# A change to a kernel

A Trainium2 kernel in Tile for eight cores. Each change is traced through the code before it is run; then its result is given, and at the end why.

## The inputs

From the reference program:

~~~python
kernel_name = 'mk_metaformer_d1_conv_nchw384_r4_bbacc4'
~~~

The reference program's inputs, by name, type and shape, before any split over the cores:

~~~text
x: bfloat16 [4, 96, 56, 56]
L0_conv_xl: bfloat16 [1]
L0_conv_qkv_w: bfloat16 [288, 96]
L0_conv_proj_w: bfloat16 [96, 96]
L0_conv_proj_b: bfloat16 [96]
L0_ffn_gate_w: bfloat16 [96, 4]
L0_ffn_gate_b: bfloat16 [4]
L0_ffn_w1: bfloat16 [4, 96, 384]
L0_ffn_b1: bfloat16 [4, 384]
L0_ffn_w2: bfloat16 [4, 384, 96]
L0_ffn_b2: bfloat16 [4, 96]
~~~

## The kernel

This version passes the check below.

~~~python
import numpy as np
import ml_dtypes
import concourse.bass as bass
import concourse.tile as tile
from concourse import mybir
from concourse.libnrt import PhysicalAddress, ArmIdentity
from concourse.replica_groups import get_dma_mask_from_physical
F32 = mybir.dt.float32
BF16 = mybir.dt.bfloat16
ALU = mybir.AluOpType
ACT = mybir.ActivationFunctionType
AX = mybir.AxisListType
C = 96
NT = 14
P = 112
NW = 49
WARM = (6, 3, 14, 0, 10, 8, 0, 3, 3, 2)
def input_shard_spec():
    return {"x": (("core_a", "core_b"), None, "hbm", None)}
def _consts():
    cols = {}
    parts = []
    off = 0
    def add(name, a):
        nonlocal off
        full = np.zeros((128, a.shape[1]), np.float32)
        full[: a.shape[0]] = a
        cols[name] = (off, off + a.shape[1], a.shape[0])
        off += a.shape[1]
        parts.append(full)
    add("c96", 96.0 * np.eye(96) - 1.0)
    add("ident", np.eye(128))
    add("ones", np.ones((128, 1)))
    p = np.arange(P)
    j = (p % 56) // 8
    k = np.arange(27) % 9
    ok = (k[None, :] >= j[:, None]) & (k[None, :] <= j[:, None] + 2)
    add("p7", (j[:, None] == np.arange(7)[None, :]) / 64.0)
    cols["early"] = (0, off, 128)
    hd = np.arange(96) // 12
    add("hm", (hd[:, None] == np.arange(8)[None, :]).astype(np.float32))
    add("dg", (np.arange(52)[:, None] // 4 == np.arange(13)[None, :]).astype(np.float32))
    add("mask", np.tile(np.where(ok, 0.0, -1e30), (1, 14)))
    g = np.zeros((6, 9))
    g[1:6, 1:8] = 1
    add("ing", g.reshape(1, 54))
    return np.concatenate(parts, 1).astype(ml_dtypes.bfloat16), cols
def kernel(tc, ins, outs):
    nc = tc.nc
    out = outs[0]
    arr, cols = _consts()
    NCC = arr.shape[1]
    ctab = nc.inline_tensor(arr, name="consttab")
    x_d = ins["x"][0].rearrange("c h w -> c (h w)")
    by_logical = {ArmIdentity(q, n=128).logical: ArmIdentity(q, n=128).pa for q in range(128)}
    with tc.sbuf_pool(name="sb", bufs=1) as sb, tc.psum_pool(name="ps", bufs=1) as ps, (
        tc.manual_schedule(
            engines={
                mybir.EngineType.PE, mybir.EngineType.Activation, mybir.EngineType.DVE
            }
        )
    ):
        nc.scalar.preload_act_table_set("natural_log_exp_and_others")
        def bank(b, name, shape, dt=F32):
            return ps.tile(shape, dt, name=name, offset=2048 * b)
        wz = sb.tile([128, 512], BF16, name="wz")
        nc.vector.memset(wz[:], 0.0)
        def warm(n, cols=512, b=7):
            w = bank(b, "warm", [128, 512])
            for _ in range(n):
                nc.tensor.matmul(
                    w[:, 0:cols], wz[:, 0:128], wz[:, 0:cols], start=True, stop=True
                )
        warm(7)
        XN = sb.tile([C, 1568], BF16, name="XN")
        cst = sb.tile([128, NCC], BF16, name="cst")
        ne = cols["early"][1]
        nc.sync.dma_start(out=XN[:, 0:784], in_=x_d[:, 0:784])
        nc.scalar.dma_start(out=XN[:, 784:], in_=x_d[:, 784:])
        nc.sync.dma_start(out=cst[:, :ne], in_=ctab[:, 0:ne])
        nc.scalar.dma_start(out=cst[:, ne:], in_=ctab[:, ne:])
        def cc(name, rows=None):
            a, b, r = cols[name]
            return cst[: (rows or r), a:b]
        qkvw = sb.tile([C, 3, C], BF16, name="qkvw")
        qv = ins["L0_conv_qkv_w"].rearrange("(h s d) c -> s h d c", s=3, d=12)
        pw = sb.tile([C, C], BF16, name="pw")
        gwt = sb.tile([C, 4], BF16, name="gwt")
        pbt = sb.tile([C, 1], BF16, name="pbt")
        gbt = sb.tile([128, 4], BF16, name="gbt")
        nc.sync.dma_start(out=gwt[:], in_=ins["L0_ffn_gate_w"][:, :])
        for s in range(3):
            nc.sync.dma_start(out=qkvw[:, s, :], in_=qv[s])
        nc.sync.dma_start(out=pw[:], in_=ins["L0_conv_proj_w"][:, :])
        nc.sync.dma_start(out=pbt[:], in_=ins["L0_conv_proj_b"].rearrange("(c o) -> c o", o=1))
        nc.sync.dma_start(
            out=gbt[:],
            in_=ins["L0_ffn_gate_b"].rearrange("(o e) -> o e", o=1).broadcast_to([128, 4]),
        )
        W1 = sb.tile([C + 1, 4, 384], BF16, name="W1")
        nc.sync.dma_start(out=W1[0:C], in_=ins["L0_ffn_w1"].rearrange("e d h -> d e h"))
        nc.sync.dma_start(
            out=W1[C : C + 1], in_=ins["L0_ffn_b1"].rearrange("(o e) h -> o e h", o=1)
        )
        W2 = sb.tile([128, 4, 3, C], BF16, name="W2")
        for e in range(4):
            nc.sync.dma_start(
                out=W2[:, e], in_=ins["L0_ffn_w2"][e].rearrange("(k p) d -> p k d", p=128)
            )
        B2 = sb.tile([52, C], BF16, name="B2")
        nc.sync.dma_start(
            out=B2[:], in_=ins["L0_ffn_b2"][:, :].unsqueeze(0).broadcast_to([13, 4, C])
        )
        pid_sp = nc.sync.partition_id()
        pid_dve = nc.vector.partition_id()
        half = pid_dve % 2
        other = (pid_dve + 1) % 2
        def const(name, v):
            t = sb.tile([128, 1], F32, name=name)
            nc.vector.memset(t[:], v)
            return t
        eps1 = const("eps1", 1e-6)
        eps2 = const("eps2", 1e-5)
        sfp = sb.tile([C, 6, 9], BF16, name="sfp")
        nc.vector.memset(sfp[:], 0.0)
        XO = sb.tile([C, 1664], BF16, name="XO")
        AT = sb.tile([54, 1664], BF16, name="AT")
        sq2 = sb.tile([C, 1664], BF16, name="sq2")
        TT = sb.tile([C + 1, 1568], BF16, name="TT")
        for t in (XO, AT, sq2):
            nc.gpsimd.memset(t[:, 1568:], 0.0)
        Sown = sb.tile([C, 7, 2, 7], F32, name="Sown")
        nc.gpsimd.memset(Sown[:], 0.0)
        Srec = sb.tile([C, 7, 2, 7], F32, name="Srec")
        nc.gpsimd.memset(Srec[:, 0:2], 0.0)
        igt = sb.tile([C, 105], BF16, name="igt")
        nc.gpsimd.memset(igt[:, 104:105], 1.0)
        qm = sb.tile([C, 9, 36], BF16, name="qm")
        nc.gpsimd.memset(qm[:], 0.0)
        aT = sb.tile([NW, 8, 6, 9], BF16, name="aT")
        nc.gpsimd.memset(aT[:], 0.0)
        Ad = sb.tile([P, 4 * 225], BF16, name="Ad")
        nc.gpsimd.memset(Ad[:], 0.0)
        nc.gpsimd.tensor_copy(igt[:, 0:96], cc("ident")[:C, :C])
        nc.gpsimd.memset(TT[C : C + 1, :], 1.0)
        Wvm = sb.tile([C, 8, C], BF16, name="Wvm")
        nc.gpsimd.tensor_tensor(
            Wvm[:],
            qkvw[:, 2, :].unsqueeze(1).broadcast_to([C, 8, C]),
            cc("hm").unsqueeze(2).broadcast_to([C, 8, C]),
            ALU.mult,
        )
        def swap(recv, pairs):
            with tc.collective(
                replica_groups=[list(range(8))], shared_outs=[recv], sems=1,
                alternate_barrier_sems=True,
            ) as col:
                (sem,) = col.sems
                for arm in tc.SwitchCoreId([mybir.EngineType.Pool], n=128):
                    rank = arm.logical % 8
                    peer = by_logical[arm.logical - rank + (rank ^ 1)]
                    for to, of in pairs:
                        col.remote_dma(
                            to, of, remote_sem=sem, pid=peer.pnc, routing_id=peer.rid,
                            dma_engine_mask=get_dma_mask_from_physical(
                                arm.pa.phys, peer.phys
                            ),
                        )
                    n = bin(get_dma_mask_from_physical(peer.phys, arm.pa.phys)).count("1")
                    col.wait_inc(sem, n * len(pairs), acquire=[recv])
        GR = ((0, 448), (448, 896), (896, 1344), (1344, 1568))
        offs = (half * 1120, half * 224 + 448, other * 672 + 224, other * 1344)
        for (a, b), off in zip(GR, offs):
            nc.vector.tensor_copy(XO[:, a:b], XN[:, bass.ds(off, b - a)])
        xcs = sb.tile([P, NT, 97], BF16, name="xcs")
        rs = sb.tile([P, NT], F32, name="rs")
        lnv = sb.tile([P, NT], F32, name="lnv")
        prs = sb.tile([P, NT, 7], BF16, name="prs")
        pss = bank(5, "pss", [P, NT])
        psf = bank(6, "psf", [C, 28])
        def tiles(q):
            return range(4 * q, min(4 * q + 4, NT))
        def ssum(q, sq):
            for t, i in enumerate(tiles(q)):
                nc.tensor.matmul(
                    pss[:, i : i + 1], sq[:, t * P : (t + 1) * P], cc("ones")[:C, :],
                    start=True, stop=True,
                )
        sqs = []
        for q, (a, b) in enumerate(GR):
            n = (b - a) // P
            pxc = bank(q % 3, "pxc", [C, 512])[:, 0 : b - a]
            pxt = bank(3 + q % 2, "pxt", [P, 512])[:, 0 : 96 * n].rearrange(
                "p (t c) -> p t c", c=96
            )
            nc.tensor.matmul(pxc, cc("c96", C), XO[:, a:b], start=True, stop=True)
            for t, i in enumerate(tiles(q)):
                nc.tensor.matmul(
                    pxt[:, t, :], XO[:, i * P : (i + 1) * P], cc("c96", C),
                    start=True, stop=True,
                )
            sq = sb.tile([C, 448], BF16, name="sq", tag="sq", bufs=4)
            nc.scalar.activation(sq[:, : b - a], pxc, ACT.Square, scale=1.0 / 96.0)
            nc.vector.tensor_scalar(
                xcs[:, 4 * q : 4 * q + n, 0:96], pxt, 1.0 / 96.0, None, ALU.mult
            )
            if q:
                ssum(q - 1, sqs[-1])
            sqs.append(sq)
        pgc = bank(1, "pgc", [C, 4])
        nc.tensor.matmul(pgc[:], cc("c96", C), gwt[:], start=True, stop=True)
        psw = bank(2, "psw", [C, 2, C])
        for s in range(2):
            nc.tensor.matmul(
                psw[:, s, :], qkvw[:, s, :], cc("ident")[:C, :C], start=True, stop=True
            )
        ssum(3, sqs[3])
        nc.scalar.activation(lnv[:], pss[:], ACT.Ln, bias=eps1[:P], scale=1.0 / 96.0)
        nc.scalar.activation(rs[:], lnv[:], ACT.Exp, scale=-0.5)
        nc.scalar.activation(xcs[:, :, 96:97], lnv[:].unsqueeze(2), ACT.Exp, scale=0.5)
        nc.scalar.copy(igt[:, 96:100], pgc[:])
        wT = sb.tile([C, 2, C], BF16, name="wT")
        nc.scalar.copy(wT[:], psw[:])
        warm(WARM[0], 256)
        nc.vector.tensor_tensor(
            prs[:],
            cc("p7", P).unsqueeze(1).broadcast_to([P, NT, 7]),
            rs[:].unsqueeze(2).broadcast_to([P, NT, 7]),
            ALU.mult,
        )
        for q in (3, 2, 1, 0):
            for i in tiles(q):
                nc.tensor.matmul(
                    psf[:, 7 * q : 7 * q + 7], xcs[:, i, 0:96], prs[:, i, :],
                    start=(i == 12), stop=True, skip_group_check=True,
                )
        sfs = sb.tile([C, 2, 7], F32, name="sfs")
        sfr = sb.tile([C, 2, 7], F32, name="sfr")
        nc.vector.tensor_copy(sfs[:], psf[:, 14:28].rearrange("c (a b) -> c a b", b=7))
        swap(sfr[:], [(sfr[:], sfs[:])])
        nc.vector.tensor_copy(
            sfp[:, 1:4, 1:8], psf[:, 0:21].rearrange("c (a b) -> c a b", b=7)
        )
        nc.vector.tensor_tensor(igt[:, 100:104], pgc[:], igt[:, 96:100], ALU.subtract)
        rss = sb.tile([P, NT], F32, name="rss")
        nc.vector.tensor_scalar(rss[:], rs[:], float(C) ** -0.5, None, ALU.mult)
        WV = sb.tile([C, 8, 105], BF16, name="WV")
        warm(WARM[1], 256)
        NE = 105
        psp = bank(0, "psp", [C, NE])
        nc.tensor.matmul(psp[:], pw[:], igt[:], start=True, stop=True)
        psb = bank(1, "psb", [1, NE])
        nc.tensor.matmul(psb[:], pbt[:], igt[:], start=True, stop=True)
        pT = sb.tile([C, NE], BF16, name="pT")
        nc.scalar.copy(pT[:], psp[:])
        pbe = sb.tile([1, NE], BF16, name="pbe")
        nc.scalar.copy(pbe[:], psb[:])
        nc.vector.tensor_tensor(sfp[:, 4, 1:8], sfs[:, 1, :], sfr[:, 1, :], ALU.add)
        nc.vector.tensor_copy(sfp[:, 5, 1:8], sfr[:, 0, :])
        warm(WARM[9], 256)
        E = sb.tile([P, NT, 27], F32, name="E")
        sm = sb.tile([P, NT], F32, name="sm")
        rsum = sb.tile([P, NT], F32, name="rsum")
        Ars = sb.tile([P, NT, 27], BF16, name="Ars")
        w = sb.tile([P, NT], F32, name="w")
        mx = sb.tile([P, NT], F32, name="mx")
        HG = ((0, 7), (7, 14))
        pls = []
        for g, (t0, t1) in enumerate(HG):
            n = t1 - t0
            pl = bank(3 + g, "pl", [P, 512])[:, 0 : 27 * n]
            nc.tensor.matmul(
                pl, cc("ident")[:P, :P], cc("mask", P)[:, 0 : 27 * n],
                start=True, stop=True, skip_group_check=True,
            )
            pl3 = pl.rearrange("p (t k) -> p t k", k=27)
            for i in range(t0, t1):
                q = i // 4
                nc.tensor.matmul(
                    pl3[:, i - t0, :],
                    XO[:, i * P : (i + 1) * P],
                    sfp[:, q : q + 3, :].rearrange("c a b -> c (a b)"),
                    start=False, stop=True, skip_group_check=True,
                )
            pls.append(pl3)
        pwvs = []
        for g in range(2):
            pwv = bank((2, 0)[g], "pwv", [C, 4, NE])
            for h in range(4):
                nc.tensor.matmul(
                    pwv[:, h, :], Wvm[:, 4 * g + h, :], pT[:], start=True, stop=True
                )
            pwvs.append(pwv)
        warm(WARM[2], 256)
        d = sb.tile([P, NT, 27], F32, name="d")
        def b27(a):
            return a.unsqueeze(2).broadcast_to([P, 7, 27])
        for g, (t0, t1) in enumerate(HG):
            gs = slice(t0, t1)
            nc.vector.tensor_reduce(mx[:, gs], pls[g], AX.X, ALU.max)
            nc.vector.tensor_tensor(d[:, gs, :], pls[g], b27(mx[:, gs]), ALU.subtract)
            nc.vector.tensor_tensor(d[:, gs, :], d[:, gs, :], b27(rss[:, gs]), ALU.mult)
            nc.scalar.activation(E[:, gs, :], d[:, gs, :], ACT.Exp)
        g0, g1 = (slice(a, b) for a, b in HG)
        nc.vector.tensor_reduce(sm[:, g0], E[:, g0, :], AX.X, ALU.add)
        nc.vector.reciprocal(rsum[:, g0], sm[:, g0])
        nc.vector.tensor_reduce(sm[:, g1], E[:, g1, :], AX.X, ALU.add)
        nc.vector.tensor_tensor(w[:, g0], rsum[:, g0], rs[:, g0], ALU.mult)
        nc.vector.reciprocal(rsum[:, g1], sm[:, g1])
        nc.vector.tensor_tensor(Ars[:, g0, :], E[:, g0, :], b27(w[:, g0]), ALU.mult)
        nc.vector.tensor_tensor(w[:, g1], rsum[:, g1], rs[:, g1], ALU.mult)
        nc.vector.tensor_tensor(Ars[:, g1, :], E[:, g1, :], b27(w[:, g1]), ALU.mult)
        pSA = bank(5, "pSA", [C, 2, 64])
        for g, (t0, t1) in enumerate(HG):
            for v in range(2):
                for i in range(t0, t1):
                    q = i // 4
                    lhs = xcs[:, i, 0:96] if v == 0 else xcs[:, i, 96:97].broadcast_to([P, C])
                    nc.tensor.matmul(
                        pSA[:, v, 9 * q : 9 * q + 27], lhs, Ars[:, i, :],
                        start=(i == 0 and v == 0), stop=True, skip_group_check=True,
                    )
        for g in range(2):
            nc.scalar.copy(WV[:, 4 * g : 4 * g + 4, :], pwvs[g][:])
        band = Ad[:].rearrange("p (q y) -> p q y", y=225)[:, :, 0:216].rearrange(
            "p q (t k) -> p q t k", k=54
        )[:, :, :, 0:27]
        nc.vector.tensor_tensor(
            band[:, 0:3],
            E[:, 0:12, :].rearrange("p (q t) k -> p q t k", t=4),
            rsum[:, 0:12].rearrange("p (q t) -> p q t", t=4)
            .unsqueeze(3).broadcast_to([P, 3, 4, 27]),
            ALU.mult,
        )
        nc.vector.tensor_tensor(
            band[:, 3, 0:2],
            E[:, 12:14, :],
            rsum[:, 12:14].unsqueeze(2).broadcast_to([P, 2, 27]),
            ALU.mult,
        )
        inner = (
            pSA[:, :, 0:54].rearrange("c v (a b) -> c a v b", b=9)[:, 1:6, :, 1:8]
        )
        Ssend = sb.tile([C, 5, 2, 7], F32, name="Ssend")
        nc.vector.tensor_copy(Ssend[:, ::-1], inner)
        swap(Srec[:, 2:7], [(Srec[:, 2:7], Ssend[:])])
        nc.scalar.copy(Sown[:, 0:5, 0, :], inner[:, :, 0, :])
        nc.scalar.activation(Sown[:, 0:5, 1, :], inner[:, :, 1, :], ACT.Copy, bias=1e-12)
        B2blk = sb.tile([52, 13, C], BF16, name="B2blk")
        nc.gpsimd.tensor_tensor(
            B2blk[:],
            B2[:].unsqueeze(1).broadcast_to([52, 13, C]),
            cc("dg").unsqueeze(2).broadcast_to([52, 13, C]),
            ALU.mult,
        )
        for g in range(2):
            ptr = bank((6, 0)[g], "ptr", [54, 784], BF16)
            for t in range(7):
                i = 7 * g + t
                nc.tensor.transpose(
                    ptr[:, t * P : t * P + P], Ad[:, 54 * i : 54 * i + 54], cc("ident")[:P, :P]
                )
            if g == 0:
                nc.scalar.copy(AT[:, 0:784], ptr[:])
            else:
                nc.vector.tensor_copy(AT[:, 784:1568], ptr[:])
        warm(WARM[4], 256)
        St = sb.tile([C, 7, 2, 7], F32, name="St")
        nc.vector.tensor_tensor(St[:], Sown[:], Srec[:], ALU.add)
        ra = sb.tile([C, 7, 7], F32, name="ra")
        nc.vector.reciprocal(ra[:], St[:, :, 1, :])
        sft = sb.tile([C, 7, 7], BF16, name="sft")
        nc.vector.tensor_tensor(sft[:], St[:, :, 0, :], ra[:], ALU.mult)
        sfl = sft[:].rearrange("c a b -> c (a b)")
        pq = bank(1, "pq", [C, 35])
        pk = bank(2, "pk", [C, NW])
        nc.tensor.matmul(pq[:], wT[:, 0, :], sfl[:, 0:35], start=True, stop=True)
        nc.tensor.matmul(pk[:], wT[:, 1, :], sfl, start=True, stop=True)
        nc.vector.scalar_tensor_tensor(
            qm[:, 0:8, 0:35],
            pq[:].unsqueeze(1).broadcast_to([C, 8, 35]),
            12.0 ** -0.5,
            cc("hm").unsqueeze(2).broadcast_to([C, 8, 35]),
            ALU.mult, ALU.mult,
        )
        kb = sb.tile([C, NW], BF16, name="kb")
        nc.scalar.copy(kb[:], pk[:])
        VP8 = sb.tile([NW, 8, NE], BF16, name="VP8")
        for g in range(2):
            pvp = bank((3, 4)[g], "pvp", [NW, 4, NE])
            nc.tensor.matmul(
                pvp[:].rearrange("n h o -> n (h o)"), sfl,
                WV[:, 4 * g : 4 * g + 4, :].rearrange("c h o -> c (h o)"),
                start=True, stop=True,
            )
            nc.scalar.copy(VP8[:, 4 * g : 4 * g + 4, :], pvp[:])
        G = 108
        plg = bank(5, "plg", [G, 3, NW])
        for i in range(3):
            nc.tensor.matmul(
                plg[:, i, :], qm[:, 3 * i : 3 * i + 3, :].rearrange("c a b -> c (a b)"), kb[:],
                start=True, stop=True,
            )
        NTK = 13
        LCH = ((0, 512), (512, 1024), (1024, 1536), (1536, 1568))
        CH = ((0, 512), (512, 1024), (1024, 1344), (1344, 1568))
        TL = [(128 * t, 128) for t in range(10)] + [(1280, 64), (1344, 128), (1472, 96)]
        CT = ((0, 4), (4, 8), (8, 11), (11, 13))
        L = [bank((1, 2, 0)[k], f"L{k}", [C, 512]) for k in range(3)]
        sx = bank(6, "sx", [128, 512])
        pg = sx[:, 0:104].rearrange("p (t g) -> p t g", g=8)
        pxd = sx[:C, 128:160]
        pxs = [L[0][:], L[1][:], L[2][:], pxd]
        for k in range(3):
            a, b = LCH[k]
            nc.tensor.matmul(pxs[k], cc("c96", C), XO[:, a:b], start=True, stop=False)
        for t, (a, n) in enumerate(TL):
            nc.tensor.matmul(
                pg[:, t, :], XO[:, a : a + 128], igt[:, 96:104],
                start=(t == 0), stop=True, skip_group_check=True,
            )
        nc.tensor.matmul(
            pxd, cc("c96", C), XO[:, 1536:1568], start=False, stop=True, skip_group_check=True
        )
        warm(WARM[5], 256)
        amx = sb.tile([G, 3], F32, name="amx")
        nc.vector.tensor_reduce(amx[:], plg[:], AX.X, ALU.max, negate=True)
        ae = sb.tile([G, 3, NW], F32, name="ae")
        asm = sb.tile([G, 3], F32, name="asm")
        for i in range(3):
            nc.scalar.activation(
                ae[:, i, :], plg[:, i, :], ACT.Exp, bias=amx[:, i : i + 1],
                accum_out=asm[:, i : i + 1],
            )
        nc.vector.reciprocal(asm[:], asm[:])
        at = sb.tile([G, 3, NW], BF16, name="at")
        nc.vector.tensor_tensor(
            at[:], ae[:], asm[:].unsqueeze(2).broadcast_to([G, 3, NW]), ALU.mult
        )
        patA = bank(3, "patA", [NW, 2, G], BF16)
        patB = bank(4, "patB", [NW, G], BF16)
        for i in range(2):
            nc.tensor.transpose(patA[:, i, :], at[:, i, :], cc("ident")[:G, :G])
        nc.tensor.transpose(patB[:], at[:, 2, :], cc("ident")[:G, :G])
        def heads(a, n):
            return a.rearrange("n (h m) -> n h m", m=36)[:, 0:n, 0:35].rearrange(
                "n h (a b) -> n h a b", b=7
            )
        nc.vector.tensor_copy(
            aT[:, 0:6, 1:6, 1:8], heads(patA[:].rearrange("n g m -> n (g m)"), 6)
        )
        nc.scalar.copy(aT[:, 6:8, 1:6, 1:8], heads(patB[:], 2))
        ppo = bank(5, "ppo", [54, NE])
        nc.tensor.matmul(ppo[:], cc("ing"), pbe[:], start=True, stop=False)
        warm(WARM[6], 256)
        for h in (6, 7, 0, 1, 2, 3, 4, 5):
            nc.tensor.matmul(
                ppo[:], aT[:, h].rearrange("n a b -> n (a b)"), VP8[:, h, :],
                start=False, stop=(h == 5),
            )
        warm(WARM[7], 256)
        poc = sb.tile([54, C], BF16, name="poc")
        nc.vector.tensor_scalar(
            poc[:], ppo[:, 0:96], 96.0, ppo[:, 104:105], ALU.mult, ALU.subtract
        )
        po = sb.tile([54, NE], BF16, name="po")
        nc.scalar.copy(po[:], ppo[:])
        for k in (1, 0, 2):
            a, b = LCH[k]
            nc.tensor.matmul(pxs[k], poc[:], AT[:, a:b], start=False, stop=True)
        nc.tensor.matmul(
            pxd, poc[:], AT[:, 1536:1568], start=False, stop=True, skip_group_check=True
        )
        for t, (a, n) in enumerate(TL):
            nc.tensor.matmul(
                pg[:, t, :], AT[:, a : a + 128], po[:, 96:104],
                start=False, stop=True, skip_group_check=True,
            )
        x2c = sb.tile([C, 1568], BF16, name="x2c")
        def center(k):
            a, b = LCH[k]
            nc.vector.tensor_scalar(x2c[:, a:b], pxs[k], 1.0 / 96.0, None, ALU.mult)
        for k in (0, 2, 3):
            a, b = LCH[k]
            nc.scalar.activation(sq2[:, a:b], pxs[k], ACT.Square, scale=1.0 / 96.0)
        center(1)
        nc.vector.tensor_tensor(sq2[:, 512:1024], x2c[:, 512:1024], x2c[:, 512:1024], ALU.mult)
        center(0)
        center(3)
        px5 = bank(5, "px5", [128, 512])
        warm(6, 256)
        pss2 = px5[:, 0:NTK]
        for t in (0, 1, 2, 3, 4, 5, 6, 7, 8, 9, 10, 11, 12):
            a = TL[t][0]
            nc.tensor.matmul(
                pss2[:, t : t + 1], sq2[:, a : a + 128], cc("ones")[:C, :],
                start=True, stop=True,
            )
        ln2 = sb.tile([128, NTK], F32, name="ln2")
        nc.scalar.activation(ln2[:], pss2, ACT.Ln, bias=eps2[:], scale=1.0 / 96.0)
        rsb = sb.tile([128, NTK], BF16, name="rsb")
        nc.scalar.activation(rsb[:], ln2[:], ACT.Exp, scale=-0.5)
        rsn = sb.tile([128, NTK], F32, name="rsn")
        nc.scalar.activation(rsn[:], ln2[:], ACT.Exp, scale=-0.5)
        prb = [bank((3, 4, 7)[k], f"prb{k}", [C, 512]) for k in range(3)]
        prb.append(px5[:C, 64:96])
        warm(WARM[8], 256)
        for t, (a, n) in enumerate(TL):
            for k, (la, lb) in enumerate(LCH):
                lo, hi = max(a, la), min(a + n, lb)
                if lo < hi:
                    nc.tensor.matmul(
                        prb[k][:, lo - la : hi - la],
                        rsb[:, t : t + 1].broadcast_to([128, C]),
                        cc("ident")[:, lo - a : hi - a], start=True, stop=True,
                    )
        def t4(name):
            return sb.tile([128, NTK, 4], F32, name=name)
        def b14(a):
            return a.unsqueeze(2).broadcast_to([128, NTK, 4])
        def norm(k):
            a, b = LCH[k]
            nc.vector.tensor_tensor(TT[0:C, a:b], prb[k][:, : b - a], x2c[:, a:b], ALU.mult)
        g0 = t4("g0")
        nc.vector.tensor_copy(g0[:], pg[:, :, 0:4])
        center(2)
        g1 = t4("g1")
        nc.vector.tensor_tensor(g1[:], pg[:, :, 4:8], g0[:], ALU.add)
        nc.vector.scalar_tensor_tensor(
            g1[:], g1[:], 1.0 / 96.0, b14(rsn[:]), ALU.mult, ALU.mult
        )
        nc.vector.tensor_tensor(
            g1[:], g1[:], gbt[:].unsqueeze(1).broadcast_to([128, NTK, 4]), ALU.add
        )
        gm = sb.tile([128, NTK], F32, name="gm")
        nc.vector.tensor_reduce(gm[:], g1[:], AX.X, ALU.max)
        nc.vector.tensor_tensor(g1[:], g1[:], b14(gm[:]), ALU.subtract)
        norm(0)
        ge = t4("ge")
        nc.scalar.activation(ge[:], g1[:], ACT.Exp)
        M = t4("M")
        MT = sb.tile([52, 128], BF16, name="MT")
        g2 = t4("g2")
        nc.vector.tensor_scalar(g2[:], g1[:], 0.0, -1e30, ALU.is_ge, ALU.mult)
        nc.vector.tensor_tensor(g2[:], g2[:], g1[:], ALU.add)
        norm(1)
        nc.vector.tensor_reduce(gm[:], g2[:], AX.X, ALU.max)
        nc.vector.tensor_tensor(g2[:], g1[:], b14(gm[:]), ALU.is_ge)
        gz = sb.tile([128, NTK], F32, name="gz")
        nc.vector.tensor_reduce(gz[:], ge[:], AX.X, ALU.add)
        nc.vector.tensor_tensor(g2[:], g2[:], ge[:], ALU.mult)
        gs2 = sb.tile([128, NTK], F32, name="gs2")
        nc.vector.tensor_reduce(gs2[:], g2[:], AX.X, ALU.add)
        norm(3)
        nc.vector.scalar_tensor_tensor(gs2[:], gz[:], 1e-9, gs2[:], ALU.mult, ALU.add)
        nc.vector.reciprocal(gs2[:], gs2[:])
        nc.vector.tensor_tensor(M[:], g2[:], b14(gs2[:]), ALU.mult)
        norm(2)
        Mb = sb.tile([128, NTK, 4], BF16, name="Mb")
        nc.vector.tensor_copy(Mb[:], M[:])
        warm(0, 256)
        land = sb.tile([C, 8, 1344], BF16, name="land")
        land3 = sb.tile([C, 4, 2, 224], BF16, name="land3")
        osb = sb.tile([C, 1568], BF16, name="osb")
        small = [0]
        def sbank(name, shape, dt=F32):
            small[0] ^= 1
            return bank(6 + small[0], name, shape, dt)
        def gate_bias():
            pmt = sbank("pmt", [52, 128], BF16)
            nc.tensor.transpose(pmt[:], Mb[:].rearrange("p t e -> p (t e)"), cc("ident"))
            nc.vector.tensor_copy(MT[:], pmt[:])
        acc = {}
        def first_half(i, k, e):
            a, b = CH[k]
            n = b - a
            big = bank(3 * (i % 2), "big", [128, 3, 512])
            for j in range(3):
                nc.tensor.matmul(
                    big[:, j, 0:n], W1[:, e, j * 128 : (j + 1) * 128], TT[:, a:b],
                    start=True, stop=True,
                )
            h = sb.tile([128, 3, 512], BF16, name="h", tag="h", bufs=3)
            nc.scalar.activation(h[:, :, 0:n], big[:, :, 0:n], ACT.Gelu)
            return h
        def second_half(k, e, h):
            if e == 0:
                acc[k] = (
                    sb.tile([128, 4, C], F32, name="acc", tag="acc", bufs=2),
                    sb.tile([128, 4, C], BF16, name="accb", tag="accb", bufs=2),
                )
            ac, acb = acc[k]
            py = sbank("py", [128, 4, C])
            t0, t1 = CT[k]
            for t in range(t0, t1):
                a, m = TL[t]
                c0 = a - CH[k][0]
                for j in range(3):
                    nc.tensor.matmul(
                        py[:m, t - t0, :], h[:, j, c0 : c0 + m], W2[:, e, j, :],
                        start=(j == 0), stop=(j == 2),
                    )
            for t in range(t0, t1):
                m = TL[t][1]
                u = t - t0
                gcol = M[:m, t, e : e + 1]
                if e == 0:
                    nc.vector.tensor_scalar(ac[:m, u, :], py[:m, u, :], gcol, None, ALU.mult)
                else:
                    dst = acb if e == 3 else ac
                    nc.vector.scalar_tensor_tensor(
                        dst[:m, u, :], py[:m, u, :], gcol, ac[:m, u, :], ALU.mult, ALU.add
                    )
        def finish(k):
            a, b = CH[k]
            acb = acc[k][1]
            pf = sbank("pf", [C, 512])
            t0, t1 = CT[k]
            nc.tensor.matmul(
                pf[:, : b - a], po[:, 0:96], AT[:, a:b], start=True, stop=True,
                skip_group_check=True,
            )
            for t in range(t0, t1):
                m = TL[t][1]
                c0 = TL[t][0] - a
                nc.tensor.matmul(
                    pf[:, c0 : c0 + m], B2blk[:, t, :], MT[:, :m],
                    start=False, stop=True, skip_group_check=True,
                )
            for t in range(t0, t1):
                m = TL[t][1]
                c0 = TL[t][0] - a
                nc.tensor.matmul(
                    pf[:, c0 : c0 + m], acb[:m, t - t0, :], cc("ident")[:m, :m],
                    start=False, stop=True, skip_group_check=True,
                )
            nc.vector.tensor_tensor(osb[:, a:b], pf[:, : b - a], XO[:, a:b], ALU.add)
        steps = [(k, e) for k in range(4) for e in range(4)]
        hs = {}
        for i, (k, e) in enumerate(steps):
            hs[i] = first_half(i, k, e)
            if i >= 1:
                second_half(*steps[i - 1], hs[i - 1])
            if i == 2:
                gate_bias()
            if i >= 2 and steps[i - 2][1] == 3:
                finish(steps[i - 2][0])
        second_half(*steps[-1], hs[15])
        finish(3)
        with tc.collective(
            replica_groups=[list(range(8))], shared_outs=[land[:], land3[:]], sems=4
        ) as col:
            sems = col.sems
            for arm in tc.SwitchCoreId([mybir.EngineType.Pool], n=128):
                rank = arm.logical % 8
                base = arm.logical - rank
                dst = by_logical[base]
                if rank == 0:
                    col.wait_entry_barrier(synchronizes=[land[:], land3[:]])
                for g, (a, b) in enumerate(GR):
                    to = land[:, rank, a:b] if g < 3 else land3[:, rank // 2, rank % 2, :]
                    if rank == 0:
                        nc.gpsimd.tensor_copy(to, osb[:, a:b])
                        tot = sum(
                            bin(get_dma_mask_from_physical(
                                by_logical[base + q].phys, dst.phys)).count("1")
                            for q in range(1, 8)
                        )
                        col.wait_inc(
                            sems[g], tot, acquire=[land[:, :, a:b] if g < 3 else land3[:]]
                        )
                    else:
                        mask = get_dma_mask_from_physical(arm.pa.phys, dst.phys)
                        col.remote_dma(
                            to, osb[:, a:b],
                            remote_sem=sems[g], pid=dst.pnc, routing_id=dst.rid,
                            dma_engine_mask=mask,
                        )
            o = out.rearrange("i c h w -> c i (h w)")
            lv = land[:].rearrange("c (i h) t -> c i h t", h=2)
            for g, (a, b) in enumerate(GR[:3]):
                for hh in range(2):
                    d = a if hh == 0 else 3136 - b
                    nc.sync.dma_start(
                        out=o[:, :, d : d + b - a], in_=lv[:, :, hh, a:b], cond=(pid_sp == 0)
                    )
            nc.sync.dma_start(
                out=o[:, :, 1344:1792], in_=land3[:].rearrange("c i h t -> c i (h t)"),
                cond=(pid_sp == 0),
            )
~~~

## The check

Each version is built for the chip and then run in the instruction-level simulator with its race detector on. The run must end, and the outputs must be finite and agree with the reference within bounds. A version can fail by a data race, a semaphore race, a deadlock, NaN or inf, wrong values, a read of memory that it has not written, or a refusal by the build. The simulator fills memory that was never written with NaN and refuses most reads of bytes that still belong to an earlier tile. Tile gives a tile its slot at its first write; tiles of one tag take their slots in the order in which the code first writes them, while other ready work may be reordered; a deadlock over slots is found when the kernel is built.

## Change 1, to the kernel above

~~~diff
--- before.py
+++ after.py
@@ -14,7 +14,7 @@
 NT = 14
 P = 112
 NW = 49
-WARM = (6, 3, 14, 0, 10, 8, 0, 3, 3, 2)
+WARM = (5, 3, 12, 0, 5, 6, 0, 2, 3, 2)
 def input_shard_spec():
     return {"x": (("core_a", "core_b"), None, "hbm", None)}
 def _consts():
@@ -107,9 +107,10 @@
             nc.sync.dma_start(
                 out=W2[:, e], in_=ins["L0_ffn_w2"][e].rearrange("(k p) d -> p k d", p=128)
             )
-        B2 = sb.tile([52, C], BF16, name="B2")
+        B2 = sb.tile([65, C], BF16, name="B2")
+        nc.gpsimd.memset(B2[:], 0.0)
         nc.sync.dma_start(
-            out=B2[:], in_=ins["L0_ffn_b2"][:, :].unsqueeze(0).broadcast_to([13, 4, C])
+            out=B2[:52], in_=ins["L0_ffn_b2"][:, :].unsqueeze(0).broadcast_to([13, 4, C])
         )
         pid_sp = nc.sync.partition_id()
         pid_dve = nc.vector.partition_id()
@@ -124,11 +125,13 @@
         sfp = sb.tile([C, 6, 9], BF16, name="sfp")
         nc.vector.memset(sfp[:], 0.0)
         XO = sb.tile([C, 1664], BF16, name="XO")
-        AT = sb.tile([54, 1664], BF16, name="AT")
+        AT = sb.tile([65, 1664], BF16, name="AT")
         sq2 = sb.tile([C, 1664], BF16, name="sq2")
         TT = sb.tile([C + 1, 1568], BF16, name="TT")
-        for t in (XO, AT, sq2):
+        for t in (XO, sq2):
             nc.gpsimd.memset(t[:, 1568:], 0.0)
+        xcs = sb.tile([P, NT, 128], BF16, name="xcs")
+        sq1 = sb.tile([C, 1600], BF16, name="sq1")
         Sown = sb.tile([C, 7, 2, 7], F32, name="Sown")
         nc.gpsimd.memset(Sown[:], 0.0)
         Srec = sb.tile([C, 7, 2, 7], F32, name="Srec")
@@ -141,6 +144,14 @@
         nc.gpsimd.memset(aT[:], 0.0)
         Ad = sb.tile([P, 4 * 225], BF16, name="Ad")
         nc.gpsimd.memset(Ad[:], 0.0)
+        po = sb.tile([65, 105], BF16, name="po")
+        poc = sb.tile([65, C], BF16, name="poc")
+        MT = sb.tile([65, 128], BF16, name="MT")
+        for t in (po, poc, MT):
+            nc.gpsimd.memset(t[:], 0.0)
+        nc.gpsimd.memset(AT[:], 0.0)
+        nc.gpsimd.memset(xcs[:, :, 97:128], 0.0)
+        nc.gpsimd.memset(sq1[:, 1568:], 0.0)
         nc.gpsimd.tensor_copy(igt[:, 0:96], cc("ident")[:C, :C])
         nc.gpsimd.memset(TT[C : C + 1, :], 1.0)
         Wvm = sb.tile([C, 8, C], BF16, name="Wvm")
@@ -172,41 +183,38 @@
         offs = (half * 1120, half * 224 + 448, other * 672 + 224, other * 1344)
         for (a, b), off in zip(GR, offs):
             nc.vector.tensor_copy(XO[:, a:b], XN[:, bass.ds(off, b - a)])
-        xcs = sb.tile([P, NT, 97], BF16, name="xcs")
         rs = sb.tile([P, NT], F32, name="rs")
         lnv = sb.tile([P, NT], F32, name="lnv")
         prs = sb.tile([P, NT, 7], BF16, name="prs")
-        pss = bank(5, "pss", [P, NT])
-        psf = bank(6, "psf", [C, 28])
+        pss = bank(5, "pss", [128, NT])
+        psf = bank(6, "psf", [128, 28])
         def tiles(q):
             return range(4 * q, min(4 * q + 4, NT))
-        def ssum(q, sq):
-            for t, i in enumerate(tiles(q)):
-                nc.tensor.matmul(
-                    pss[:, i : i + 1], sq[:, t * P : (t + 1) * P], cc("ones")[:C, :],
+        def ssum(q):
+            for i in tiles(q):
+                nc.tensor.matmul(
+                    pss[:, i : i + 1], sq1[:, i * P : i * P + 128], cc("ones")[:C, :],
                     start=True, stop=True,
                 )
-        sqs = []
         for q, (a, b) in enumerate(GR):
             n = (b - a) // P
             pxc = bank(q % 3, "pxc", [C, 512])[:, 0 : b - a]
-            pxt = bank(3 + q % 2, "pxt", [P, 512])[:, 0 : 96 * n].rearrange(
+            pxt = bank(3 + q % 2, "pxt", [128, 512])[:, 0 : 96 * n].rearrange(
                 "p (t c) -> p t c", c=96
             )
             nc.tensor.matmul(pxc, cc("c96", C), XO[:, a:b], start=True, stop=True)
             for t, i in enumerate(tiles(q)):
                 nc.tensor.matmul(
-                    pxt[:, t, :], XO[:, i * P : (i + 1) * P], cc("c96", C),
+                    pxt[:, t, :], XO[:, i * P : i * P + 128], cc("c96", C),
                     start=True, stop=True,
                 )
-            sq = sb.tile([C, 448], BF16, name="sq", tag="sq", bufs=4)
-            nc.scalar.activation(sq[:, : b - a], pxc, ACT.Square, scale=1.0 / 96.0)
+            nc.scalar.activation(sq1[:, a:b], pxc, ACT.Square, scale=1.0 / 96.0)
             nc.vector.tensor_scalar(
-                xcs[:, 4 * q : 4 * q + n, 0:96], pxt, 1.0 / 96.0, None, ALU.mult
-            )
-            if q:
-                ssum(q - 1, sqs[-1])
-            sqs.append(sq)
+                xcs[:, 4 * q : 4 * q + n, 0:96], pxt[:P], 1.0 / 96.0, None, ALU.mult
+            )
+            if q > 1:
+                ssum(q - 2)
+        ssum(2)
         pgc = bank(1, "pgc", [C, 4])
         nc.tensor.matmul(pgc[:], cc("c96", C), gwt[:], start=True, stop=True)
         psw = bank(2, "psw", [C, 2, C])
@@ -214,8 +222,8 @@
             nc.tensor.matmul(
                 psw[:, s, :], qkvw[:, s, :], cc("ident")[:C, :C], start=True, stop=True
             )
-        ssum(3, sqs[3])
-        nc.scalar.activation(lnv[:], pss[:], ACT.Ln, bias=eps1[:P], scale=1.0 / 96.0)
+        ssum(3)
+        nc.scalar.activation(lnv[:], pss[:P], ACT.Ln, bias=eps1[:P], scale=1.0 / 96.0)
         nc.scalar.activation(rs[:], lnv[:], ACT.Exp, scale=-0.5)
         nc.scalar.activation(xcs[:, :, 96:97], lnv[:].unsqueeze(2), ACT.Exp, scale=0.5)
         nc.scalar.copy(igt[:, 96:100], pgc[:])
@@ -231,15 +239,15 @@
         for q in (3, 2, 1, 0):
             for i in tiles(q):
                 nc.tensor.matmul(
-                    psf[:, 7 * q : 7 * q + 7], xcs[:, i, 0:96], prs[:, i, :],
+                    psf[:, 7 * q : 7 * q + 7], xcs[:, i, :], prs[:, i, :],
                     start=(i == 12), stop=True, skip_group_check=True,
                 )
         sfs = sb.tile([C, 2, 7], F32, name="sfs")
         sfr = sb.tile([C, 2, 7], F32, name="sfr")
-        nc.vector.tensor_copy(sfs[:], psf[:, 14:28].rearrange("c (a b) -> c a b", b=7))
+        nc.vector.tensor_copy(sfs[:], psf[:C, 14:28].rearrange("c (a b) -> c a b", b=7))
         swap(sfr[:], [(sfr[:], sfs[:])])
         nc.vector.tensor_copy(
-            sfp[:, 1:4, 1:8], psf[:, 0:21].rearrange("c (a b) -> c a b", b=7)
+            sfp[:, 1:4, 1:8], psf[:C, 0:21].rearrange("c (a b) -> c a b", b=7)
         )
         nc.vector.tensor_tensor(igt[:, 100:104], pgc[:], igt[:, 96:100], ALU.subtract)
         rss = sb.tile([P, NT], F32, name="rss")
@@ -268,9 +276,9 @@
         pls = []
         for g, (t0, t1) in enumerate(HG):
             n = t1 - t0
-            pl = bank(3 + g, "pl", [P, 512])[:, 0 : 27 * n]
-            nc.tensor.matmul(
-                pl, cc("ident")[:P, :P], cc("mask", P)[:, 0 : 27 * n],
+            pl = bank(3 + g, "pl", [128, 512])[:, 0 : 27 * n]
+            nc.tensor.matmul(
+                pl, cc("ident")[:P, :], cc("mask", P)[:, 0 : 27 * n],
                 start=True, stop=True, skip_group_check=True,
             )
             pl3 = pl.rearrange("p (t k) -> p t k", k=27)
@@ -278,11 +286,11 @@
                 q = i // 4
                 nc.tensor.matmul(
                     pl3[:, i - t0, :],
-                    XO[:, i * P : (i + 1) * P],
+                    XO[:, i * P : i * P + 128],
                     sfp[:, q : q + 3, :].rearrange("c a b -> c (a b)"),
                     start=False, stop=True, skip_group_check=True,
                 )
-            pls.append(pl3)
+            pls.append(pl3[:P])
         pwvs = []
         for g in range(2):
             pwv = bank((2, 0)[g], "pwv", [C, 4, NE])
@@ -295,13 +303,14 @@
         d = sb.tile([P, NT, 27], F32, name="d")
         def b27(a):
             return a.unsqueeze(2).broadcast_to([P, 7, 27])
-        for g, (t0, t1) in enumerate(HG):
-            gs = slice(t0, t1)
-            nc.vector.tensor_reduce(mx[:, gs], pls[g], AX.X, ALU.max)
-            nc.vector.tensor_tensor(d[:, gs, :], pls[g], b27(mx[:, gs]), ALU.subtract)
+        g0, g1 = (slice(a, b) for a, b in HG)
+        for gs, pl3 in zip((g0, g1), pls):
+            nc.vector.tensor_reduce(mx[:, gs], pl3, AX.X, ALU.max)
+        for gs, pl3 in zip((g0, g1), pls):
+            nc.vector.tensor_tensor(d[:, gs, :], pl3, b27(mx[:, gs]), ALU.subtract)
+        for gs in (g0, g1):
             nc.vector.tensor_tensor(d[:, gs, :], d[:, gs, :], b27(rss[:, gs]), ALU.mult)
             nc.scalar.activation(E[:, gs, :], d[:, gs, :], ACT.Exp)
-        g0, g1 = (slice(a, b) for a, b in HG)
         nc.vector.tensor_reduce(sm[:, g0], E[:, g0, :], AX.X, ALU.add)
         nc.vector.reciprocal(rsum[:, g0], sm[:, g0])
         nc.vector.tensor_reduce(sm[:, g1], E[:, g1, :], AX.X, ALU.add)
@@ -310,12 +319,12 @@
         nc.vector.tensor_tensor(Ars[:, g0, :], E[:, g0, :], b27(w[:, g0]), ALU.mult)
         nc.vector.tensor_tensor(w[:, g1], rsum[:, g1], rs[:, g1], ALU.mult)
         nc.vector.tensor_tensor(Ars[:, g1, :], E[:, g1, :], b27(w[:, g1]), ALU.mult)
-        pSA = bank(5, "pSA", [C, 2, 64])
+        pSA = bank(5, "pSA", [128, 2, 64])
         for g, (t0, t1) in enumerate(HG):
             for v in range(2):
                 for i in range(t0, t1):
                     q = i // 4
-                    lhs = xcs[:, i, 0:96] if v == 0 else xcs[:, i, 96:97].broadcast_to([P, C])
+                    lhs = xcs[:, i, :] if v == 0 else xcs[:, i, 96:97].broadcast_to([P, 128])
                     nc.tensor.matmul(
                         pSA[:, v, 9 * q : 9 * q + 27], lhs, Ars[:, i, :],
                         start=(i == 0 and v == 0), stop=True, skip_group_check=True,
@@ -339,18 +348,18 @@
             ALU.mult,
         )
         inner = (
-            pSA[:, :, 0:54].rearrange("c v (a b) -> c a v b", b=9)[:, 1:6, :, 1:8]
+            pSA[:C, :, 0:54].rearrange("c v (a b) -> c a v b", b=9)[:, 1:6, :, 1:8]
         )
         Ssend = sb.tile([C, 5, 2, 7], F32, name="Ssend")
         nc.vector.tensor_copy(Ssend[:, ::-1], inner)
         swap(Srec[:, 2:7], [(Srec[:, 2:7], Ssend[:])])
         nc.scalar.copy(Sown[:, 0:5, 0, :], inner[:, :, 0, :])
         nc.scalar.activation(Sown[:, 0:5, 1, :], inner[:, :, 1, :], ACT.Copy, bias=1e-12)
-        B2blk = sb.tile([52, 13, C], BF16, name="B2blk")
+        B2blk = sb.tile([65, 13, C], BF16, name="B2blk")
         nc.gpsimd.tensor_tensor(
             B2blk[:],
-            B2[:].unsqueeze(1).broadcast_to([52, 13, C]),
-            cc("dg").unsqueeze(2).broadcast_to([52, 13, C]),
+            B2[:].unsqueeze(1).broadcast_to([65, 13, C]),
+            cc("dg", 65).unsqueeze(2).broadcast_to([65, 13, C]),
             ALU.mult,
         )
         for g in range(2):
@@ -360,10 +369,7 @@
                 nc.tensor.transpose(
                     ptr[:, t * P : t * P + P], Ad[:, 54 * i : 54 * i + 54], cc("ident")[:P, :P]
                 )
-            if g == 0:
-                nc.scalar.copy(AT[:, 0:784], ptr[:])
-            else:
-                nc.vector.tensor_copy(AT[:, 784:1568], ptr[:])
+            nc.scalar.copy(AT[:54, 784 * g : 784 * g + 784], ptr[:])
         warm(WARM[4], 256)
         St = sb.tile([C, 7, 2, 7], F32, name="St")
         nc.vector.tensor_tensor(St[:], Sown[:], Srec[:], ALU.add)
@@ -459,12 +465,10 @@
                 start=False, stop=(h == 5),
             )
         warm(WARM[7], 256)
-        poc = sb.tile([54, C], BF16, name="poc")
         nc.vector.tensor_scalar(
-            poc[:], ppo[:, 0:96], 96.0, ppo[:, 104:105], ALU.mult, ALU.subtract
-        )
-        po = sb.tile([54, NE], BF16, name="po")
-        nc.scalar.copy(po[:], ppo[:])
+            poc[:54], ppo[:, 0:96], 96.0, ppo[:, 104:105], ALU.mult, ALU.subtract
+        )
+        nc.scalar.copy(po[:54], ppo[:])
         for k in (1, 0, 2):
             a, b = LCH[k]
             nc.tensor.matmul(pxs[k], poc[:], AT[:, a:b], start=False, stop=True)
@@ -488,7 +492,7 @@
         center(0)
         center(3)
         px5 = bank(5, "px5", [128, 512])
-        warm(6, 256)
+        warm(5, 256)
         pss2 = px5[:, 0:NTK]
         for t in (0, 1, 2, 3, 4, 5, 6, 7, 8, 9, 10, 11, 12):
             a = TL[t][0]
@@ -536,10 +540,10 @@
         nc.vector.tensor_reduce(gm[:], g1[:], AX.X, ALU.max)
         nc.vector.tensor_tensor(g1[:], g1[:], b14(gm[:]), ALU.subtract)
         norm(0)
+        norm(3)
         ge = t4("ge")
         nc.scalar.activation(ge[:], g1[:], ACT.Exp)
         M = t4("M")
-        MT = sb.tile([52, 128], BF16, name="MT")
         g2 = t4("g2")
         nc.vector.tensor_scalar(g2[:], g1[:], 0.0, -1e30, ALU.is_ge, ALU.mult)
         nc.vector.tensor_tensor(g2[:], g2[:], g1[:], ALU.add)
@@ -551,7 +555,6 @@
         nc.vector.tensor_tensor(g2[:], g2[:], ge[:], ALU.mult)
         gs2 = sb.tile([128, NTK], F32, name="gs2")
         nc.vector.tensor_reduce(gs2[:], g2[:], AX.X, ALU.add)
-        norm(3)
         nc.vector.scalar_tensor_tensor(gs2[:], gz[:], 1e-9, gs2[:], ALU.mult, ALU.add)
         nc.vector.reciprocal(gs2[:], gs2[:])
         nc.vector.tensor_tensor(M[:], g2[:], b14(gs2[:]), ALU.mult)
@@ -567,9 +570,9 @@
             small[0] ^= 1
             return bank(6 + small[0], name, shape, dt)
         def gate_bias():
-            pmt = sbank("pmt", [52, 128], BF16)
+            pmt = bank(7, "pmt", [52, 128], BF16)
             nc.tensor.transpose(pmt[:], Mb[:].rearrange("p t e -> p (t e)"), cc("ident"))
-            nc.vector.tensor_copy(MT[:], pmt[:])
+            nc.vector.tensor_copy(MT[:52], pmt[:])
         acc = {}
         def first_half(i, k, e):
             a, b = CH[k]
@@ -597,7 +600,7 @@
                 c0 = a - CH[k][0]
                 for j in range(3):
                     nc.tensor.matmul(
-                        py[:m, t - t0, :], h[:, j, c0 : c0 + m], W2[:, e, j, :],
+                        py[:, t - t0, :], h[:, j, c0 : c0 + 128], W2[:, e, j, :],
                         start=(j == 0), stop=(j == 2),
                     )
             for t in range(t0, t1):
@@ -639,12 +642,12 @@
         hs = {}
         for i, (k, e) in enumerate(steps):
             hs[i] = first_half(i, k, e)
+            if i >= 2 and steps[i - 2][1] == 3:
+                finish(steps[i - 2][0])
             if i >= 1:
                 second_half(*steps[i - 1], hs[i - 1])
-            if i == 2:
+            if i == 1:
                 gate_bias()
-            if i >= 2 and steps[i - 2][1] == 3:
-                finish(steps[i - 2][0])
         second_half(*steps[-1], hs[15])
         finish(3)
         with tc.collective(
~~~

### Trace

1. Hunks in order.
- `WARM` and `warm(5, 256)`: fewer dummy matmuls into bank 7.
- `B2` becomes [65, C], zeroed by gpsimd, with the DMA into rows 0:52.
- `AT` becomes [65, 1664] and is zeroed whole; `xcs` becomes [P, 14, 128]; `sq1` [C, 1600] replaces the `sq` tag.
- `po`, `poc` and `MT` become 65-row tiles, declared early and zeroed.
- `pss`, `psf`, `pxt`, `pl` and `pSA` get 128 partitions (banks 5, 6, 3/4, 3/4, 5), with 128-column stationary operands; readers slice `[:P]` or `[:C]`.
- `ssum` lags by two groups.
- The DVE softmax order is regrouped; both `AT` copies go to ScalarE; `B2blk` gets 65 rows with `cc("dg", 65)`.
- `norm(3)` moves up; `pmt` is pinned to bank 7 and `gate_bias` runs at i = 1.
- `py[:, ...]` is fed by `h[:, j, c0 : c0 + 128]`; `finish` precedes `second_half`.

2. Padding rows. Does `B2blk` read unwritten rows 52:65? `B2[:]` is zeroed before the DMA, a write-after-write on one tile that Tile orders. `cc("dg", 65)` reads `cst[:65]`; `_consts` fills `full = np.zeros((128, ...))` and the DMA loads all 128 rows. Those rows are zero times zero.

3. `po`, `poc`, `AT`, `MT`. Each has a full memset in the gpsimd block before any use; the later writes cover `[:54]` or `[:52]`. The contraction in `finish` is 65 rows on both sides: `po[:, 0:96]` with `AT[:, a:b]`, and `B2blk[:, t, :]` with `MT[:, :m]`. Rows beyond the real ones are zero, so the sums are unchanged. `po` is 105 wide, equal to `NE`, so the copy from `ppo[:]` fits.

4. Wide `XO` reads. `XO[:, i * P : i * P + 128]` for i = 0 is 0:128; for i = 3 it is 336:464, crossing into group 1. All four `XO` copies precede the loop in the code, so 448:464 is written. For i = 13 it is 1456:1584, where `XO[:, 1568:]` is memset and 1584 < 1664.

5. Wide `sq1` reads. At q = 2, `ssum(0)` reads up to i = 3, 336:464; group 1's Square wrote 448:896 at q = 1. At q = 3, `ssum(1)` reaches i = 7, 784:912, with group 2 written at q = 2. `ssum(2)` after the loop reaches i = 11, 1232:1360, with group 3 written. `ssum(3)` ends at 1584, covered by `memset(sq1[:, 1568:], 0.0)` to 1600. The lag of two is what makes each read a written one.

6. Wide `xcs`. Columns 97:128 are memset, 0:96 come from DVE, and 96 from the `ACT.Exp` with scale 0.5, issued before the `psf` matmuls. All 128 are written. Extra rows of `psf` and `pSA` are discarded by `[:C]`. The first `psf` matmul, i = 12, has `start`; it clears the bits over all four quadrants it writes, as the Trainium skill's PSUM page states (bank times written quadrants). Later columns overwrite, then accumulate. `pSA` at i = 0, v = 0 is the same.

7. `pl`. `cc("ident")[:P, :]` is [112, 128], so output rows 112:128 get zero and are then accumulated. `pls.append(pl3[:P])` keeps the readers to 112. Each DVE op has one PSUM tensor input. Renaming the loop variable `pl3` touches no later use.

8. ScalarE `AT` copies. `ptr` in banks 6 and 0 waits for DVE's `band` and, in bank 0, for the earlier ScalarE `WV` copies. Neither needs an instruction behind the copies, so no cycle forms.

9. `norm(3)` early. `prb[3]` is `px5[:C, 64:96]`, whose matmuls precede; `center(3)` is already issued. Bank 5 is next taken by `big` at i = 1, in program order after it. Closed.

10. `pmt` in bank 7. `second_half(0)` toggles `small` to 1, so its `py` is also in bank 7. `gate_bias` follows at i = 1; DVE reads that `py` first, then PE transposes. Step 2's `py` goes to bank 6. The overlap by address is serialized, and `Mb` was written before the loop. `finish(0)` at i = 5 uses `acc[0]`, finished by `second_half(3)` at i = 4, and `MT` from i = 1. The `acc` tag has two slots, and only k = 0 and k = 1 are live. No deadlock.

11. `h[:, j, c0 : c0 + 128]`. Are all 128 columns written? The only writer is `nc.scalar.activation(h[:, :, 0:n], big[:, :, 0:n], ACT.Gelu)`, n = b - a, on a tile [128, 3, 512] of tag "h" with `bufs=3`.
- i = 0, k = 0: n = 512, t = 0..3, c0 = 0, 128, 256, 384; the last read is 384:512. Written.
- i = 4..7, k = 1: n = 512, the same.
- i = 8, k = 2, `CH[2] = (1024, 1344)`: n = 320. t = 8: 0:128. t = 9: 128:256. t = 10, TL = (1280, 64): c0 = 256, read 256:384. Columns 320:384 are not written by this tile.
- i = 12, k = 3: n = 224. t = 11: 0:128. t = 12: c0 = 128, read 128:256, of which 224:256 is unwritten.
The old form read `c0 + m`, 256 + 64 = 320 and 128 + 96 = 224, exactly the written extent.

12. What sits in those bytes? With three slots taken in order, the tile of i = 8 follows that of i = 5 (k = 1), which wrote all 512 columns. The bytes 320:384 in each of the three j rows are therefore stale Gelu results of an earlier tile, never rewritten under the new one. No memset covers `h`. Does discarding help? The bad columns only feed `py` rows 64:128, and the readers use `py[:m]` with m = 64, so values would survive. But the check refuses the read itself, by its statement on bytes that still belong to an earlier tile.

13. Forecast. Steps 2 to 10 close on memsets, on `[:P]` slices or on program order. Step 11 does not: on every schedule the PE reads `h[:, 0, 256:384]` at step (k = 2, e = 0) with 64 columns left from the tile of i = 5. It does not depend on timing, and nothing earlier is found to fail. The expected first failure is a refused read of another tile's data.

Verdict before the run: it reads memory that it has not written, or goes out of bounds (chance of passing: 7 in 100).

### Result

The version read memory that it had not written, or went out of bounds.

~~~text
concourse.bass_interp.WorkerFailure: Worker process crashed during simulation: 1 (exit code 1), 2 (exit code 1), 3 (exit code 1), 4 (exit code 1), 5 (exit code 1), 6 (exit code 1), 7 (exit code 1), 8 (exit code 1)
Worker 1 raised RuntimeError: Attempt to read data for sbuf tensor h_1328 (id: 92) accessed memory that's potentially conflicting with
- h_1246 (line 586, id: 87)
(The other workers' errors are in this exception's `raised`, and on stderr.)
~~~

## Trying a fix

Steps 11 and 12 found this. `h_1328` (id 92) is the tile read; `h_1246` (line 586, id 87) is the older owner of the bytes. All eight workers crashed. A repair can write each ragged chunk's `h` to its last 128-column boundary.

~~~diff
--- before.py
+++ after.py
@@ -128,5 +128,5 @@
         AT = sb.tile([65, 1664], BF16, name="AT")
         sq2 = sb.tile([C, 1664], BF16, name="sq2")
-        TT = sb.tile([C + 1, 1568], BF16, name="TT")
+        TT = sb.tile([C + 1, 1600], BF16, name="TT")
         for t in (XO, sq2):
             nc.gpsimd.memset(t[:, 1568:], 0.0)
@@ -155,4 +155,5 @@
         nc.gpsimd.tensor_copy(igt[:, 0:96], cc("ident")[:C, :C])
         nc.gpsimd.memset(TT[C : C + 1, :], 1.0)
+        nc.gpsimd.memset(TT[0:C, 1568:], 0.0)
         Wvm = sb.tile([C, 8, C], BF16, name="Wvm")
         nc.gpsimd.tensor_tensor(
@@ -577,9 +578,9 @@
         def first_half(i, k, e):
             a, b = CH[k]
-            n = b - a
+            n = -(-(b - a) // 128) * 128
             big = bank(3 * (i % 2), "big", [128, 3, 512])
             for j in range(3):
                 nc.tensor.matmul(
-                    big[:, j, 0:n], W1[:, e, j * 128 : (j + 1) * 128], TT[:, a:b],
+                    big[:, j, 0:n], W1[:, e, j * 128 : (j + 1) * 128], TT[:, a : a + n],
                     start=True, stop=True,
                 )
~~~

The padded n is 512, 512, 384 and 256, so Gelu writes every column that `second_half` reads. `TT` is read to 1408 and 1600; its tail is zero with ones in row 96, so the surplus stays finite and lands in `py` rows outside `:m`. `TT` grows by 64 bytes a partition, and no slot or bank order moves. The risk left is a later fault in chunks 2 and 3 or the gather that the crash hid. Chance of passing: 92 in 100.

The patched version passed the check.

The pass confirms that nothing else in change 1 trips this check; it does not test the `TT` tail and the padded n apart, and the patched version was not run on a chip. The patch cures the fault: each ragged `h` is written as far as it is read. It keeps all 128-wide operands and computes 64 and 32 extra columns per matmul and Gelu row. A memset of the `h` tail would be another place to mend. The repair also did not have to write the tail at all: reads that end at `c0 + m`, as before the change, stay within what the Gelu wrote, but give up the 128-wide operand there.

## Why change 1 failed

The rule, from the check's text, is that most reads of bytes still belonging to an earlier tile are refused, this matmul's among them, whatever becomes of the result. Before the change each read ended at `c0 + m`, and the last one of a chunk exactly where the Gelu stopped. By the code only the checker objects: a stationary column feeds only its own output row, and every reader takes `py[:m]`. Not run on a chip.

The trace in hindsight. The forecast before the run was right, and steps 11 and 12 decided it.

Step 5 is false in "The lag of two is what makes each read a written one." In each trip the Square comes before the `ssum` call, so a lag of one would do: `ssum(0)` at q = 1 reads up to 464, and the Square of that trip has already written 448:896.

The gap at i = 12, columns 224:256, does not remain in the patched version, where n is 256 there. Its pass also leaves the padding rows and wide reads of steps 2 to 7 without objection from the simulator.

To carry over. To carry over: when a matmul operand is widened to a full 128 columns, compare its end in each trip of a rotating tag with the extent written in that same trip: harmless discarded rows do not excuse the read, while a producer padded to the same boundary, with its own inputs padded too, does satisfy this check.
